# A change to a kernel

A Trainium2 kernel in Tile. Each change is traced through the code before it is run; then its result is given, and at the end why.

## The inputs

The reference program's inputs, by name, type and shape:

~~~text
x: float32 [16, 64, 256]
ctx_768: float32 [16, 1024, 192]
L0_xattn_Wq: float32 [256, 256]
L0_xattn_bq: float32 [256]
L0_xattn_Wk: float32 [256, 192]
L0_xattn_bk: float32 [256]
L0_xattn_Wv: float32 [256, 192]
L0_xattn_bv: float32 [256]
L0_attn_w_qkv: float32 [256, 768]
L0_attn_ln_w: float32 [256]
L0_attn_w_proj: float32 [256, 256]
L0_ffn_gate_w: float32 [8, 256]
L0_ffn_w1: float32 [8, 256, 704]
L0_ffn_w2: float32 [8, 704, 256]
L0_ffn_w3: float32 [8, 256, 704]
L0_ffn_sw1: float32 [256, 384]
L0_ffn_sw2: float32 [384, 256]
L0_ffn_sw3: float32 [256, 384]
L1_xattn_Wq: float32 [256, 256]
L1_xattn_bq: float32 [256]
L1_xattn_Wkv: float32 [512, 192]
L1_xattn_bkv: float32 [512]
L1_xattn_Wo: float32 [256, 256]
L1_xattn_bo: float32 [256]
L1_attn_attention_mask: int32 [4, 512]
L1_attn_ln_attn_g: float32 [256]
L1_attn_ln_attn_b: float32 [256]
L1_attn_Wq: float32 [256, 256]
L1_attn_bq: float32 [256]
L1_attn_Wk: float32 [256, 256]
L1_attn_bk: float32 [256]
L1_attn_Wv: float32 [256, 256]
L1_attn_bv: float32 [256]
L1_attn_ln_conv_g: float32 [256]
L1_attn_ln_conv_b: float32 [256]
L1_attn_conv_w: float32 [256, 64, 4]
L1_attn_conv_b: float32 [256]
L1_attn_ln_boom_g: float32 [256]
L1_attn_ln_boom_b: float32 [256]
L1_attn_Wb: float32 [1024, 256]
L1_attn_bb: float32 [1024]
L1_attn_Wu: float32 [256, 1024]
L1_attn_bu: float32 [256]
L1_ffn_router_W: float32 [256, 8]
L1_ffn_router_b: float32 [8]
L1_ffn_W1: float32 [8, 256, 1024]
L1_ffn_b1: float32 [8, 1024]
L1_ffn_W2: float32 [8, 1024, 256]
L1_ffn_b2: float32 [8, 256]
L2_xattn_Wq: float32 [256, 512]
L2_xattn_Wk: float32 [192, 512]
L2_xattn_Wv: float32 [192, 512]
L2_xattn_Wo: float32 [512, 256]
L2_xattn_bo: float32 [256]
L2_attn_theta_log: float32 [128]
L2_attn_nu_log: float32 [128]
L2_attn_gamma_log: float32 [128]
L2_attn_B_re: float32 [128, 256]
L2_attn_B_im: float32 [128, 256]
L2_attn_C_re: float32 [256, 128]
L2_attn_C_im: float32 [256, 128]
L2_attn_D: float32 [256]
L2_ffn_Wg: float32 [256, 8]
L2_ffn_bg: float32 [8]
L2_ffn_W1: float32 [8, 256, 1024]
L2_ffn_W2: float32 [8, 256, 1024]
L2_ffn_W3: float32 [8, 1024, 256]
L3_xattn_Wq: float32 [256, 512]
L3_xattn_Wk: float32 [192, 512]
L3_xattn_Wv: float32 [192, 512]
L3_xattn_Wo: float32 [512, 256]
L3_xattn_bo: float32 [256]
L3_attn_in_proj_w: float32 [256, 1024]
L3_attn_conv_w: float32 [512, 1, 3]
L3_attn_conv_b: float32 [512]
L3_attn_x_proj_w: float32 [512, 544]
L3_attn_dt_proj_w: float32 [512, 512]
L3_attn_dt_proj_b: float32 [512]
L3_attn_out_proj_w: float32 [512, 256]
L3_attn_A_log: float32 [512, 16]
L3_attn_D_param: float32 [512]
L3_ffn_k0: bool [512, 1024]
L3_ffn_k1: bool [1024, 1024]
L3_ffn_k2: bool [1024, 256]
L3_ffn_s0: float32 []
L3_ffn_s1: float32 []
L3_ffn_s2: float32 []
~~~

## The kernel

This version passes the check below. Parts that the changes do not touch are left out, as marked.

~~~python
import numpy as np
import concourse.bass as bass
import concourse.tile as tile
from concourse import mybir
from concourse.masks import make_causal_mask, make_identity, make_upper_triangular
F32 = mybir.dt.float32
I32 = mybir.dt.int32
U8 = mybir.dt.uint8
AF = mybir.ActivationFunctionType
ALU = mybir.AluOpType
AX = mybir.AxisListType
PSUM = bass.MemoryType.PSUM
B, S, D = 16, 64, 256
T = B * S
NT = T // 128
KEYS, CD = 1024, 192
HC = CD // 2
NK = KEYS // 128
E = 8
L0_BLOCKS = 2 * T // 128 + E - 1
L1_BLOCKS = T // 128 + E - 1
CAP = 160
# ... lines 23 to 29 left out
class Net:
# ... lines 31 to 34 left out
    def evict(self, out, in_):
        self.flip ^= 1
        if self.flip:
            self.nc.vector.tensor_copy(out, in_)
        else:
            self.nc.scalar.copy(out, in_)
    def mm(self, out, pairs):
        for n, (lhsT, rhs) in enumerate(pairs):
            self.nc.tensor.matmul(
                out, lhsT, rhs, start=n == 0, stop=n == len(pairs) - 1
            )
    def misc(self, shape):
        return self.ps_misc.tile(shape, F32, tag="misc", name="misc")
    def add_to_x(self, i, ps):
        self.nc.vector.tensor_tensor(
            self.xs[:, i, :], self.xs[:, i, :], ps, ALU.add
        )
    def col(self, name, n=0, rows=128):
        at = VEC_AT[name] + n
        return self.vecs[:rows, at : at + 1]
# ... lines 55 to 68 left out
    def carve(self, rows, *shape):
        n = int(np.prod(shape))
        v = self.ring_tile[:rows, self.ring_at : self.ring_at + n]
# ... lines 72 to 78 left out
    def load(self, name, n=None, p=128):
        src = self.a[name] if n is None else self.a[name][n]
        rows, f = src.shape
        c = rows // p
# ... lines 83 to 90 left out
    def load_ctx_weights(self, name, row):
# ... lines 92 to 95 left out
        self.nc.sync.dma_start(w[HC : HC + 1, 1, :], self.a[row])
        return w
    def norm_tile(self, src, eps):
        nc = self.nc
        st = self.small.tile([128, 6], F32, name="ln_st")
        nc.vector.bn_stats(st, src)
        mv = self.small.tile([128, 2], F32, name="ln_mv")
        nc.vector.bn_aggr(mv, st)
        ve = self.small.tile([128, 1], F32, name="ln_ve")
        nc.vector.tensor_scalar(ve, mv[:, 1:2], eps, None, ALU.add)
        rs = self.small.tile([128, 1], F32, name="ln_rs")
        nc.gpsimd.tensor_tensor(rs, ve, self.nhalf, ALU.pow)
        return mv, rs
    def norm(self, src, eps, out, put):
        nc = self.nc
        for i in range(NT):
            mv, rs = self.norm_tile(src[:, i, :], eps)
            o = out(i)
            nc.vector.tensor_scalar(
                o, src[:, i, :], mv[:, 0:1], rs, ALU.subtract, ALU.mult
            )
            put(i, self.transposed(o))
    def transposed(self, o):
        ps = self.misc([128, 2, 128])
        for c in range(2):
            self.nc.tensor.transpose(
                ps[:, c, :], o[:, c * 128 : (c + 1) * 128], self.ident
            )
        return ps
    def norm_x(self):
        self.htok = self.act.tile([128, NT, D], F32, tag="htok", name="htok")
        self.hT = self.act.tile([128, 2, T], F32, tag="hT", name="hT")
        self.norm(
            self.xs, 1e-5, lambda i: self.htok[:, i, :],
            lambda i, ps: self.evict(self.hT[:, :, i * 128 : (i + 1) * 128], ps),
        )
    def more_ctx(self, pool):
        for _ in range(2):
# ... lines 134 to 138 left out
            self.ctxT.append(cT)
            self.ctx.append(ck)
# ... lines 141 to 153 left out
    def exp_rows(self, sc, sums=None):
        nmx = self.small.tile([128, 1], F32, name="nmx")
        self.nc.vector.tensor_reduce(nmx, sc, AX.X, ALU.max, negate=True)
        p = self.lp.tile([128, KEYS], F32, tag="p", bufs=2 if sums is None else 4, name="p")
        self.nc.scalar.activation(p, sc, AF.Exp, bias=nmx, accum_out=sums)
        return p
    def keys_first(self, p):
        pT = self.lp.tile([128, NK, 128], F32, tag="pT", bufs=self.n_pT, name="pT")
        for g in range(2):
            ps = self.lps.tile([128, 4, 128], F32, tag="t", bufs=2, name="ps_t")
            for u in range(4):
                at = (g * 4 + u) * 128
                self.nc.tensor.transpose(ps[:, u, :], p[:, at : at + 128], self.ident)
            if g:
                self.nc.scalar.copy(pT[:, 4:8, :], ps)
            else:
                self.nc.vector.tensor_copy(pT[:, 0:4, :], ps)
        return pT
    def averages(self, o, width):
        r = self.small.tile([128, 1], F32, name="av_r")
        self.nc.vector.reciprocal(r, o[:, CD : CD + 1])
        on = self.lp.tile([128, CD + 1], F32, tag="on", bufs=2, name="on")
        self.nc.vector.tensor_scalar(on[:, :width], o[:, :width], r, None, ALU.mult)
        return on
    def staggered(self, first, second, items):
        held = None
        for x in items:
            got = (x, first(x))
            if held is not None:
                second(*held)
            held = got
        second(*held)
# ... lines 186 to 191 left out
    def L0_xattn(self):
# ... lines 193 to 198 left out
        for half in range(2):
            cols = bass.ts(half, 512)
            for o in range(2):
                ps = self.misc([128, 512])
# ... lines 203 to 207 left out
        for half in range(2):
            cols = bass.ts(half, 512)
            for ch in range(2):
                rows = HC + ch
                ps = self.misc([rows, 512])
                self.mm(ps, [(wk[:, o, ch * HC : ch * HC + rows], qT[:, o, cols]) for o in range(2)])
                self.evict(qp[:rows, ch, cols], ps)
        def first(i):
            ctx = [self.fetch_ctx(2 * i + par) for par in range(2)]
            sc = self.lps.tile([128, KEYS], F32, tag="sc", bufs=2, name="sc")
            for kh in range(2):
                keys = bass.ts(kh, 512)
                for ch in range(2):
                    for par in range(2):
                        b = 2 * i + par
                        nc.tensor.matmul(
                            sc[64 * par : 64 * par + 64, keys], qp[: HC + ch, ch, b * S : (b + 1) * S],
                            ctx[par][0][: HC + ch, ch, keys], start=ch == 0, stop=ch == 1,
                        )
            return ctx, self.exp_rows(sc)
        def second(i, got):
            ctx, p = got
            pT = self.keys_first(p)
            o = self.misc([128, CD + 1])
            for t in range(NK):
                for par in range(2):
                    nc.tensor.matmul(
                        o[64 * par : 64 * par + 64, :], pT[:, t, 64 * par : 64 * par + 64], ctx[par][1][:, t, :],
# ... lines 236 to 238 left out
            ps = self.misc([128, 2, 128])
            nc.tensor.transpose(ps[:HC, 0, :], on[:, :HC], self.ident)
            nc.tensor.transpose(ps[: HC + 1, 1, :], on[:, HC:], self.ident)
            onT = self.lp.tile([HC + 1, 2, 128], F32, tag="onT", bufs=2, name="onT")
            nc.vector.tensor_copy(onT[:HC, 0, :], ps[:HC, 0, :])
            nc.scalar.copy(onT[: HC + 1, 1, :], ps[: HC + 1, 1, :])
            po = self.misc([128, D])
            self.mm(po, [(onT[: HC + ch, ch, :], wv[: HC + ch, ch, :]) for ch in range(2)])
            self.add_to_x(i, po)
        self.staggered(first, second, range(NT))
# ... lines 249 to 256 left out
    def heads64(self):
# ... lines 258 to 260 left out
        for h in range(8):
            rows = slice(64 * (h % 2), 64 * (h % 2) + 64)
            ps = self.misc([HC, 2, D])
            for ch in range(2):
                self.mm(ps[:, ch, :], [(wvT[rows, h // 2, ch * HC : (ch + 1) * HC], wo[rows, h // 2, :])])
            self.evict(wvo[:, :, h, :], ps)
        self.norm_x()
        hT = self.hT
        def queries(i):
            ps = self.misc([128, 4, 128])
# ... lines 271 to 278 left out
            for ch in range(2):
                for r in range(2):
                    rows = slice(64 * r, 64 * r + 64)
                    ps = self.misc([HC, 4, 2, S])
                    for hp in range(4):
                        self.mm(
                            ps[:, hp].rearrange("p b q -> p (b q)"),
                            [(wkT[rows, hp, ch * HC : (ch + 1) * HC], qT[rows, hp, :])],
                        )
                    to = qp[:, ch].rearrange("p b (hp r) q -> p r hp b q", r=2)[:, r]
                    self.evict(to, ps)
            return qp
        state = {}
        def first(x):
            i, par, hp = x
            if not par and not hp:
                state["qp"] = queries(i)
                state["onT"] = self.lp.tile([HC, 2, 8, 2, S], F32, tag="onT", bufs=2, name="onT")
            if not hp:
                state["ctx"] = self.fetch_ctx(2 * i + par)
            qp, ctx = state["qp"], state["ctx"]
            sc = self.lps.tile([128, KEYS], F32, tag="sc", bufs=2, name="sc")
            for kh in range(2):
                keys = bass.ts(kh, 512)
                self.mm(
                    sc[:, keys],
                    [
                        (
                            qp[:, ch, par, 2 * hp : 2 * hp + 2, :].rearrange("p h q -> p (h q)"),
                            ctx[0][:HC, ch, keys],
                        )
                        for ch in range(2)
                    ],
                )
            return ctx[1], self.exp_rows(sc), state["onT"]
        def second(x, got):
            i, par, hp = x
            ck, p, onT = got
            pT = self.keys_first(p)
            o = self.misc([128, CD + 1])
            self.mm(o, [(pT[:, t, :], ck[:, t, :]) for t in range(NK)])
            on = self.averages(o, CD)
            ps = self.misc([HC, 2, 2, S])
            for ch in range(2):
                nc.tensor.transpose(
                    ps[:, ch].rearrange("p h q -> p (h q)"), on[:, ch * HC : (ch + 1) * HC], self.ident
                )
            self.evict(onT[:, :, 2 * hp : 2 * hp + 2, par, :], ps)
            if par and hp == 3:
                po = self.misc([128, D])
                self.mm(
                    po,
                    [
                        (onT[:, ch, h].rearrange("p b q -> p (b q)"), wvo[:, ch, h, :])
                        for h in range(8)
                        for ch in range(2)
                    ]
                    + [(self.ones[:1, :], bo)],
                )
                self.add_to_x(i, po)
        self.staggered(
# ... lines 340 to 366 stand in the diff
    def L0_attn(self):
        nc = self.nc
        wqkv, wproj = self.pack()
        self.nc.sync.dma_start(
            self.hs.rearrange("(n p) d -> p n d", p=128),
            self.zero.unsqueeze(1).to_broadcast([128, SLOTS // 128, D]),
        )
        self.norm_x()
        hT = self.hT
        lw = self.lp.tile([128, 2, 2], F32, name="lw")
        for c in range(2):
# ... lines 378 to 385 stand in the diff
            self.mm(ps.rearrange("p a b -> p (a b)"), [(hT[:, c, cols], wqkv[:, c, :512]) for c in range(2)])
            sq = self.lp.tile([128, D], F32, tag="sq", bufs=2, name="sq")
            ss = self.small.tile([128, 2], F32, name="ss")
            for j in range(2):
                nc.scalar.activation(sq, ps[:, j, :], AF.Square, accum_out=ss[:, j : j + 1])
            nc.vector.tensor_scalar(ss, ss, 1.0 / D, 1e-6, ALU.mult, ALU.add)
            rr = self.small.tile([128, 2], F32, name="rr")
            nc.gpsimd.tensor_tensor(rr, ss, self.nhalf.to_broadcast([128, 2]), ALU.pow)
            qk = self.lp.tile([128, 2, D], F32, tag="qk", bufs=2, name="qk")
            for j in range(2):
# ... lines 396 to 402 stand in the diff
                    nc.tensor.transpose(pt[:, j, c, :], qk[:, j, c * 128 : (c + 1) * 128], self.ident)
            for c in range(2):
                for h in range(2):
                    nc.vector.tensor_scalar(
                        qs[:, c, 2 * i : 2 * i + 2, h, :], pt[:, 0, c, :].rearrange("p (b s) -> p b s", s=S),
# ... lines 408 to 460 stand in the diff
            self.load("L1x_WqT"), self.load_ctx_weights("L1x_WkT", "L1x_bk"),
            self.load_ctx_weights("L1x_WvT", "L1x_bv"), self.load("L1x_WoT"), self.load_row("L1x_bo"),
        )
# ... lines 464 to 481 stand in the diff
            for o in range(2):
                ps = self.misc([128, 512])
                self.mm(ps, [(wq[:, c, o * 128 : (o + 1) * 128], self.hT[:, c, cols]) for c in range(2)])
                for h in range(2):
                    nc.vector.tensor_scalar(
                        qs[:, o, half * 8 : half * 8 + 8, h, :], ps.rearrange("p (b s) -> p b s", s=S),
                        self.col("L1x_bq", o), self.pair4[:, h : h + 1], ALU.add, ALU.mult,
                    )
        kv = {}
        def keys_values(b):
            cT, _ = self.fetch_ctx(b, tokens=False)
            kT = self.lp.tile([128, 2, KEYS], F32, tag="kT", bufs=2, name="kT")
            v = self.lp.tile([128, NK, D], F32, tag="v", bufs=3, name="v")
            kv[b] = kT, v
            def keys(o, kh):
                at = bass.ts(kh, 512)
                ps = self.misc([128, 512])
                self.mm(
                    ps, [(wk[: HC + ch, ch, o * 128 : (o + 1) * 128], cT[: HC + ch, ch, at]) for ch in range(2)]
                )
                self.evict(kT[:, o, at], ps)
            def values(g):
                ps = self.misc([128, 2, D])
                for u in range(2):
                    at = slice((2 * g + u) * 128, (2 * g + u + 1) * 128)
                    self.mm(ps[:, u, :], [(cT[: HC + ch, ch, at], wv[: HC + ch, ch, :]) for ch in range(2)])
                self.evict(v[:, 2 * g : 2 * g + 2, :], ps)
            return [(lambda o=o, kh=kh: keys(o, kh)) for o in range(2) for kh in range(2)], [
                lambda g=g: values(g) for g in range(4)
            ]
        def scores(b, g, sums):
            kT = kv[b][0]
            sc = [self.lps.tile([128, KEYS], F32, tag="sc", bufs=2, name="sc") for _ in range(2)]
            c = g // 2
            for kh in range(2):
                at = bass.ts(kh, 512)
                for u in range(2):
                    rows = slice(32 * ((2 * g + u) % 4), 32 * ((2 * g + u) % 4) + 32)
                    self.mm(sc[u][:, at], [(qs[rows, c, b].rearrange("p h q -> p (h q)"), kT[rows, c, at])])
            return [self.exp_rows(sc[u], sums[:, 2 * g + u : 2 * g + u + 1]) for u in range(2)]
        def averages(b, g, pT, o):
            v = kv[b][1]
            for t in range(NK):
                for u in range(2):
                    n = 2 * g + u
                    j = n % 4
                    nc.tensor.matmul(
                        o[32 * j : 32 * j + 32, n // 4, :], v[:, t, 32 * n : 32 * n + 32], pT[u][:, t, :],
                        start=t == 0, stop=t == NK - 1,
                    )
        def weigh(b, o, sums, yT):
            r8 = self.lp.tile([128, 8], F32, tag="r8", bufs=2, name="r8")
            nc.vector.reciprocal(r8, sums)
            pr = self.misc([8, 128])
            nc.tensor.transpose(pr, r8, self.ident)
            rT = self.lp.tile([8, 128], F32, tag="rT", bufs=2, name="rT")
            nc.vector.tensor_copy(rT, pr)
            ps = self.misc([128, 2, S])
            for c in range(2):
                self.mm(ps[:, c, :], [(sel[:, h, c, :], rT[:, 64 * h : 64 * h + 64]) for h in range(2)])
            ym = self.lp.tile([128, 2, S], F32, tag="ym", bufs=2, name="ym")
            nc.vector.tensor_scalar(ym, o[:, :, :S], own[:, 0:1], None, ALU.mult)
            nc.vector.scalar_tensor_tensor(ym, o[:, :, S:], own[:, 1:2], ym, ALU.mult, ALU.add)
            par = b % 2
            nc.vector.tensor_tensor(yT[:, :, 64 * par : 64 * par + 64], ym, ps, ALU.mult)
        def project(i, yT):
            po = self.misc([128, D])
            self.mm(po, [(yT[:, c, :], wo[:, c, :]) for c in range(2)] + [(self.ones[:1, :], bo)])
            self.add_to_x(i, po)
        with self.tc.manual_schedule(engines={mybir.EngineType.PE}):
# ... lines 552 to 558 left out
            for b in range(B + 1):
                if b < B:
                    sums = self.lp.tile([128, 8], F32, tag="sums", bufs=3, name="sums")
                if b + 1 < B:
                    more = keys_values(b + 1)
                for g in range(4):
                    now = None
                    pT = []
                    if held is not None:
                        hb, hg, p, hs = held
                        pT.append(self.keys_first(p[0]))
                        if hg == 0:
                            state["o"] = self.misc([128, 2, 128])
                    if b + 1 < B:
                        more[1][g]()
                    if held is not None:
                        pT.append(self.keys_first(p[1]))
                    if b < B:
                        now = (b, g, scores(b, g, sums), sums)
                    if b + 1 < B:
                        more[0][g]()
                    if held is not None:
                        averages(hb, hg, pT, state["o"])
                    if ready is not None:
                        project(*ready)
                        ready = None
                    if held is not None and hg == 3:
                        if hb % 2 == 0:
                            state["yT"] = self.lp.tile([128, 2, 128], F32, tag="yT", bufs=2, name="yT")
                        weigh(hb, state["o"], hs, state["yT"])
                        if hb % 2:
                            ready = (hb // 2, state["yT"])
                    held = now
            if ready is not None:
                project(*ready)
    def gate_logits(self, w, row=None):
        ps = self.misc([128, NT, E])
        for i in range(NT):
            self.mm(
                ps[:, i, :],
                [(self.hT[:, c, i * 128 : (i + 1) * 128], w[:, c, :]) for c in range(2)]
                + ([] if row is None else [(self.ones[:1, :], row)]),
# ... lines 601 to 603 left out
        return self.lp.tile([128, NT, E], F32, name=name)
    def over_experts(self, x, op, name):
        r = self.lp.tile([128, NT], F32, name=name)
        self.nc.vector.tensor_reduce(r, x, AX.X, op)
        return r, r.unsqueeze(2).to_broadcast([128, NT, E])
    def gate_softmax(self, ps):
        nc = self.nc
        _, mx = self.over_experts(ps, ALU.max, "g_mx")
        p = self.gate("g_p")
        nc.vector.tensor_tensor(p, ps, mx, ALU.subtract)
        nc.scalar.activation(p, p, AF.Exp)
        r, _ = self.over_experts(p, ALU.add, "g_sum")
        nc.vector.reciprocal(r, r)
        nc.vector.tensor_tensor(p, p, r.unsqueeze(2).to_broadcast([128, NT, E]), ALU.mult)
        return p
    def first_largest(self, x, name):
        nc = self.nc
        _, mx = self.over_experts(x, ALU.max, f"{name}_mx")
        m = self.gate(f"{name}_m")
        nc.vector.tensor_tensor(m, x, mx, ALU.is_equal)
        nc.vector.tensor_tensor(m, m, self.down8.unsqueeze(1).to_broadcast([128, NT, E]), ALU.mult)
        _, at = self.over_experts(m, ALU.max, f"{name}_at")
        nc.vector.tensor_tensor(m, m, at, ALU.is_equal)
# ... lines 627 to 633 left out
        both = self.gate("t_both")
# ... lines 635 to 641 left out
    def L0_block(self, j):
        w = self.lp.tile([128, 4 * 704], F32, tag="wa", bufs=3, name="wa")
        self.gather_rows(w, self.a["L0f_w13"], self.rows[:, j : j + 1])
        w2 = self.lp.tile([128, 6 * D], F32, tag="wb", bufs=3, name="wb")
        self.gather_rows(w2, self.a["L0f_w2r"], self.rows[:, j : j + 1])
        return w.rearrange("p (u c f) -> p u c f", u=2, c=2), w2.rearrange("p (m f) -> p m f", f=D)
    def swiglu(self, w1, w3, w2, hidden, add):
        nc = self.nc
        sizes = [min(128, hidden - m * 128) for m in range((hidden + 127) // 128)]
        for half in range(2):
            cols = bass.ts(half, 512)
            hid = self.lp.tile([128, 3, 512], F32, tag="hid", bufs=2, name="hid")
            for m, n in enumerate(sizes):
                at = slice(m * 128, m * 128 + n)
                pg = self.lps.tile([128, 512], F32, tag="gu", bufs=4, name="pg")
                self.mm(pg[:n], [(w1[:, c, at], self.hT[:, c, cols]) for c in range(2)])
                pu = self.lps.tile([128, 512], F32, tag="gu", bufs=4, name="pu")
# ... lines 659 to 662 left out
            for t in range(4):
                po = self.lps.tile([128, D], F32, tag="o", bufs=2, name="po")
                self.mm(po, [(hid[:n, m, t * 128 : (t + 1) * 128], w2[:n, m, :]) for m, n in enumerate(sizes)])
                add(half * 4 + t, po)
    def L0_ffn(self):
# ... lines 668 to 671 left out
        masks, both = self.two_largest(p)
        self.scattered = []
        place, count = self.ranks(both)
        first, self.rows = self.blocks(count, L0_BLOCKS)
        at, gates = [], []
        for k, m in enumerate(masks):
            at.append(self.slots_of(m, place, first, f"s{k}"))
# ... lines 679 to 681 left out
            gates.append(self.over_experts(g, ALU.add, f"g_{k}")[0])
        self.swiglu(sw1, sw3, sw2, 384, self.add_to_x)
        sizes = [128] * 5 + [64]
        for j in range(L0_BLOCKS):
# ... lines 686 to 688 left out
            for m2 in range(3):
                ps = self.lps.tile([128, 2, 2, 128], F32, tag="gu", bufs=4, name="gu")
# ... lines 691 to 703 left out
            po = self.lps.tile([128, D], F32, tag="o", bufs=2, name="po")
            self.mm(po, [(hid[:n, m, :], w2[:n, m, :]) for m, n in enumerate(sizes)])
            self.block_out(j, po)
# ... lines 707 to 712 left out
    def ranks(self, mask):
        nc = self.nc
        before = self.lp.tile([128, NT + 1, E], F32, name="before")
# ... lines 716 to 718 left out
        ps = self.misc([128, NT + 1, E])
        def flat(x):
            return x.rearrange("p i e -> p (i e)")
        self.mm(flat(ps[:, :NT, :]), [(self.upto, flat(mask)), (self.ones, flat(before[:, :NT, :]))])
        self.mm(ps[:, NT, :], [(self.ones, before[:, NT, :])])
# ... lines 724 to 728 left out
    def blocks(self, count, n_blocks):
# ... lines 730 to 732 left out
        nc.vector.tensor_scalar(nb, nb, 0.49609375, 12582912.0, ALU.subtract, ALU.add)
        nc.vector.tensor_scalar(nb, nb, 12582912.0, None, ALU.subtract)
        end = self.lp.tile([128, E], F32, name="end")
        nc.vector.tensor_tensor_scan(end, self.ones[:, :E], nb, 0.0, ALU.mult, ALU.add)
        first = self.lp.tile([128, E], F32, name="first")
        nc.vector.tensor_tensor(first, end, nb, ALU.subtract)
        nc.vector.tensor_scalar(first, first, 128.0, 1.0, ALU.mult, ALU.subtract)
        past = self.lp.tile([128, n_blocks, E], F32, name="past")
        nc.vector.tensor_tensor(
            past, self.steps[:, :n_blocks].unsqueeze(2).to_broadcast([128, n_blocks, E]),
            end.unsqueeze(1).to_broadcast([128, n_blocks, E]), ALU.is_ge,
        )
        of = self.lp.tile([128, n_blocks], F32, name="of")
        nc.vector.tensor_reduce(of, past, AX.X, ALU.add)
        nc.vector.tensor_scalar(of, of, E - 1.0, 128.0, ALU.min, ALU.mult)
        rows = self.lp.tile([128, n_blocks], I32, name="rows")
        nc.vector.tensor_scalar(rows, of, self.lane, None, ALU.add)
        return first, rows
    def slots_of(self, mask, place, first, name):
        nc = self.nc
        t = self.gate(f"{name}_t")
        nc.vector.tensor_tensor(t, place, first.unsqueeze(1).to_broadcast([128, NT, E]), ALU.add)
        nc.vector.tensor_tensor(t, t, mask, ALU.mult)
        r, _ = self.over_experts(t, ALU.add, f"{name}_r")
        at = self.lp.tile([128, NT], I32, name=f"{name}_at32")
        nc.vector.tensor_copy(at, r)
        return at
    def scatter(self, at, group):
        for i in range(NT):
# ... lines 762 to 766 left out
            self.scattered.append(ins.ins.name)
    def read_slots(self, out, rows):
        ins = self.nc.sync.dma_start(out, self.hs[rows, :])
# ... lines 770 to 780 left out
    def block_tokens(self, j):
        hb = self.lp.tile([128, D], F32, tag="hb", bufs=3, name="hb")
        self.read_slots(hb, slice(j * 128, (j + 1) * 128))
        dT = self.lp.tile([128, 2, 128], F32, tag="dT", bufs=2, name="dT")
        self.evict(dT, self.transposed(hb))
        return dT
    def block_out(self, j, po):
        yb = self.lp.tile([128, D], F32, tag="yb", bufs=3, name="yb")
        self.nc.scalar.copy(yb, po)
        self.nc.scalar.dma_start(self.ys[j * 128 : (j + 1) * 128, :], yb)
    def pack_L1_gate(self):
        self.slot()
        w, row = self.load("L1f_rW"), self.load_row("L1f_rb")
        b2 = self.carve(E, D)
        self.nc.sync.dma_start(b2, self.a["L1f_b2"])
        return w, row, b2
    def L1_block(self, j):
        w = self.lp.tile([128, 2 * 1024 + 8], F32, tag="wa", bufs=3, name="wa")
        self.gather_rows(w, self.a["L1f_W1b"], self.rows[:, j : j + 1])
        w2 = self.lp.tile([128, 8 * D], F32, tag="wb", bufs=3, name="wb")
        self.gather_rows(w2, self.a["L1f_W2r"], self.rows[:, j : j + 1])
# ... lines 802 to 805 left out
    def L1_ffn(self):
# ... lines 807 to 813 left out
        first, self.rows = self.blocks(count, L1_BLOCKS)
        at = self.slots_of(mask, place, first, "s1")
# ... lines 816 to 818 left out
        g, _ = self.over_experts(gates, ALU.add, "g_top")
        for i in range(NT):
            pg = self.misc([E, 128])
            nc.tensor.transpose(pg, gates[:, i, :], self.ident)
            gT = self.lp.tile([E, 128], F32, tag="gT", bufs=2, name="gT")
            self.evict(gT, pg)
            po = self.misc([128, D])
            self.mm(po, [(gT, b2)])
            self.add_to_x(i, po)
        for j in range(L1_BLOCKS):
# ... lines 829 to 831 left out
            for m4 in range(2):
                ph = self.lps.tile([128, 4, 128], F32, tag="h", bufs=3, name="ph")
# ... lines 834 to 842 left out
            po = self.lps.tile([128, D], F32, tag="o", bufs=2, name="po")
            self.mm(po, [(hid[:, m, :], w2[:, m, :]) for m in range(8)])
            self.block_out(j, po)
# ... lines 846 to 856 left out
    def L2_ffn(self):
# ... lines 858 to 862 left out
        masks, both = self.two_largest(lg)
        self.scattered = []
        place, _ = self.ranks(both)
        first = self.lp.tile([128, E], F32, name="first")
        nc.vector.tensor_scalar(first, self.steps[:, :E], float(CAP), 1.0, ALU.mult, ALU.subtract)
        late = self.gate("late")
        nc.vector.tensor_scalar(late, place, float(CAP), None, ALU.is_gt)
        at, back = [], []
        for k, m in enumerate(masks):
            t = self.gate("l2_t")
            nc.vector.tensor_tensor(t, late, m, ALU.mult)
            out, _ = self.over_experts(t, ALU.add, f"l2_late{k}")
            nc.vector.tensor_tensor(t, place, first.unsqueeze(1).to_broadcast([128, NT, E]), ALU.add)
            nc.vector.tensor_tensor(t, t, m, ALU.mult)
            slot, _ = self.over_experts(t, ALU.add, f"l2_slot{k}")
# ... lines 878 to 881 left out
            nc.vector.scalar_tensor_tensor(r, self.token, float(E * CAP + k * T), out, ALU.add, ALU.mult)
            at.append(self.lp.tile([128, NT], I32, name=f"l2_at{k}"))
            nc.vector.tensor_tensor(at[k], r, inside, ALU.add)
            back.append(self.lp.tile([128, NT], I32, name=f"l2_back{k}"))
            nc.vector.scalar_tensor_tensor(back[k], out, float(E * CAP), inside, ALU.mult, ALU.add)
            self.scatter(at[k], "L2f")
        _, mx = self.over_experts(lg, ALU.max, "g_mx")
        w = self.gate("g_w")
        nc.vector.tensor_tensor(w, lg, mx, ALU.subtract)
        nc.scalar.activation(w, w, AF.Exp)
        nc.vector.tensor_tensor(w, w, both, ALU.mult)
        r, _ = self.over_experts(w, ALU.add, "g_sum")
        nc.vector.reciprocal(r, r)
        nc.vector.tensor_tensor(w, w, r.unsqueeze(2).to_broadcast([128, NT, E]), ALU.mult)
        gates = []
        for k, m in enumerate(masks):
            t = self.gate("l2_t")
            nc.vector.tensor_tensor(t, w, m, ALU.mult)
            gates.append(self.over_experts(t, ALU.add, f"g_{k}")[0])
        nc.sync.dma_start(self.ys[E * CAP : E * CAP + 128, :], self.zero)
        for e in range(E):
            w1, w2, w3 = self.pack()
            dT = self.lp.tile([128, 2, CAP], F32, tag="dT", bufs=2, name="dT")
            for s0, n in L2_CUTS:
                hb = self.lp.tile([n, D], F32, tag=f"hb{n}", bufs=2, name="hb")
                self.read_slots(hb, slice(e * CAP + s0, e * CAP + s0 + n))
                ps = self.misc([128, 2, 128])
                for c in range(2):
                    nc.tensor.transpose(ps[:, c, :n], hb[:, c * 128 : (c + 1) * 128], self.ident[:n, :n])
                self.evict(dT[:, :, s0 : s0 + n], ps[:, :, :n])
            hid = self.lp.tile([128, 8, CAP], F32, tag="hid", bufs=2, name="hid")
            for m in range(8):
                ps = self.lps.tile([128, 2, CAP], F32, tag="gu", bufs=2, name="gu")
# ... lines 915 to 919 left out
            yT = self.lp.tile([128, 2, CAP], F32, tag="yT", bufs=2, name="yT")
            ps = self.lps.tile([128, 2, CAP], F32, tag="o", bufs=2, name="po")
            for c in range(2):
                self.mm(ps[:, c, :], [(w3[:, m, c * 128 : (c + 1) * 128], hid[:, m, :]) for m in range(8)])
            self.evict(yT, ps)
            for s0, n in L2_CUTS:
                pr = self.lps.tile([128, 2, 128], F32, tag="t", bufs=2, name="pr")
                for c in range(2):
                    nc.tensor.transpose(pr[:n, c, :], yT[:, c, s0 : s0 + n], self.ident)
# ... lines 929 to 945 left out
    def L1_attn(self):
# ... lines 947 to 1023 left out
        for half in range(2):
# ... lines 1025 to 1030 left out
            for t in range(4):
                po = self.misc([128, D])
# ... lines 1033 to 1044 left out
    def L2_attn(self):
# ... lines 1046 to 1050 left out
        at = VEC_AT["L2a_logs"]
# ... lines 1052 to 1091 left out
        for half in range(2):
# ... lines 1093 to 1119 left out
            for t in range(4):
# ... lines 1121 to 1124 left out
                po = self.misc([128, D])
# ... lines 1126 to 1133 left out
    def L3_attn(self):
# ... lines 1135 to 1164 left out
        dr = big.tile([128, 4, T], F32, tag="D", bufs=1, name="dr")
# ... lines 1166 to 1189 left out
        du = big.tile([128, 4, T], F32, tag="D", bufs=1, name="du")
# ... lines 1191 to 1193 left out
        at = VEC_AT["L3a_A"]
# ... lines 1195 to 1205 left out
        with self.tc.tile_pool(name="ps_ssm", bufs=1, space=PSUM, reuse_waits="tile") as pss:
            for half in range(2):
# ... lines 1208 to 1236 left out
                for t in range(4):
                    i = half * 4 + t
                    po = self.misc([128, D])
# ... lines 1240 to 1243 left out
        got, at = [], 0
# ... lines 1245 to 1250 left out
    def L3_ffn(self):
# ... lines 1252 to 1261 left out
        sc = self.lp.tile([128, 3], F32, name="sc")
# ... lines 1263 to 1270 left out
        for half in range(2):
# ... lines 1272 to 1282 left out
            for t in range(4):
                i = half * 4 + t
                po = self.misc([128, D])
# ... lines 1286 to 1289 left out
    def constants(self, pool):
        nc = self.nc
        self.ident = pool.tile([128, 128], F32, name="ident")
# ... lines 1293 to 1295 left out
        self.ones = pool.tile([128, 128], F32, name="ones")
        nc.vector.memset(self.ones, 1.0)
        self.one = self.ones[:, :1]
        self.nhalf = pool.tile([128, 1], F32, name="nhalf")
        nc.vector.memset(self.nhalf, -0.5)
        self.causal = pool.tile([128, S], F32, name="causal")
# ... lines 1302 to 1306 left out
        def iota(name, n, base, step):
            t = pool.tile([128, n], F32, name=name)
            nc.gpsimd.iota(
                t, pattern=[[step, n]], base=base, channel_multiplier=0, allow_small_or_imprecise_dtypes=True
            )
            return t
        self.steps = iota("steps", S, 0, 1)
        self.lane = pool.tile([128, 1], F32, name="lane")
# ... lines 1315 to 1326 left out
        nc.gpsimd.iota(pi, pattern=[[0, 1]], base=0, channel_multiplier=1)
        nc.vector.tensor_scalar(pi, pi, 4, 1, ALU.logical_shift_right, ALU.bitwise_and)
        self.pair4 = pool.tile([128, 2], F32, name="pair4")
# ... lines 1330 to 1355 left out
        self.loaded, self.at, self.ctx_n = {}, 0, 0
# ... lines 1357 to 1367 left out
            tc.tile_pool(name="small", bufs=4) as self.small,
# ... lines 1369 to 1401 left out
def arrange(i):
    def cols(v):
        return v.reshape(-1, 128).T
    def row(v):
# ... lines 1406 to 1414 left out
        at = slice(64 * (g % 2), 64 * (g % 2) + 64)
# ... lines 1416 to 1488 left out
~~~

## The check

Each version is built for the chip and then run in the instruction-level simulator with its race detector on. The run must end, and the outputs must be finite and agree with the reference within bounds. A version can fail by a data race, a semaphore race, a deadlock, NaN or inf, wrong values, a read of memory that it has not written, or a refusal by the build. The simulator fills memory that was never written with NaN and refuses most reads of bytes that still belong to an earlier tile. Tile gives a tile its slot at its first write; tiles of one tag take their slots in the order in which the code first writes them, while other ready work may be reordered; a deadlock over slots is found when the kernel is built.

## Change 1, to the kernel above

~~~diff
--- before.py
+++ after.py
@@ -340,27 +340,21 @@
             first, second,
             [(i, par, hp) for i in range(NT) for par in range(2) for hp in range(4)],
         )
-    def heads16_out(self, o, y, par):
-        nc = self.nc
-        r = self.small.tile([128, 8], F32, name="h16_r")
-        nc.vector.reciprocal(r, o[:, :, 32])
-        to = y[64 * par : 64 * par + 64, :].rearrange("p (n h d) -> p n h d", h=2, d=16)
+    def pair_masks(self):
+        nc = self.nc
+        of = self.lp.tile([8, 2, 128], I32, name="of")
+        nc.gpsimd.iota(of, pattern=[[128, 2], [1, 128]], base=0, channel_multiplier=0)
+        nc.vector.tensor_scalar(of, of, 4, None, ALU.logical_shift_right)
+        head = self.lp.tile([8, 2, 128], F32, name="head")
+        nc.vector.tensor_copy(head, of)
+        mine = self.lp.tile([8, 2], F32, name="mine")
+        sel = self.lp.tile([8, 2, 2, 128], F32, name="sel")
         for h in range(2):
-            rows = slice(64 * h, 64 * h + 64)
-            nc.vector.tensor_tensor(
-                to[:, :, h, :], o[rows, :, 16 * h : 16 * h + 16],
-                r[rows].unsqueeze(2).to_broadcast([64, 8, 16]), ALU.mult,
-            )
-    def project(self, i, y, w, row=None):
-        yT = self.lp.tile([128, 2, 128], F32, tag="yT", bufs=2, name="yT")
-        self.evict(yT, self.transposed(y))
-        po = self.misc([128, D])
-        self.mm(
-            po,
-            [(yT[:, c, :], w[:, c, :]) for c in range(2)]
-            + ([] if row is None else [(self.ones[:1, :], row)]),
-        )
-        self.add_to_x(i, po)
+            nc.vector.tensor_scalar(mine[:, h : h + 1], self.lane[:8], 2.0, float(h), ALU.mult, ALU.add)
+            nc.vector.tensor_scalar(sel[:, h], head, mine[:, h : h + 1], None, ALU.is_equal)
+        own = self.lp.tile([128, 2], F32, name="own")
+        nc.vector.tensor_scalar(own, self.pair4, 4.0, None, ALU.mult)
+        return sel, own
     def pack_L0_attn(self):
         self.slot()
         return self.load("L0a_wqkv"), self.load("L0a_wproj")
@@ -378,8 +372,8 @@
             nc.vector.tensor_scalar(lw[:, c, :], self.pair4, self.col("L0a_lnw", c), None, ALU.mult)
         qs = self.lp.tile([128, 2, B, 2, S], F32, name="qs")
         kT = self.lp.tile([128, 2, T], F32, name="kT")
-        v = self.lp.tile([128, NT, 8, 33], F32, name="v")
-        nc.gpsimd.memset(v[:, :, :, 32:33], 1.0)
+        v = self.lp.tile([128, NT, D], F32, name="v")
+        sel, own = self.pair_masks()
         for i in range(NT):
             cols = slice(i * 128, (i + 1) * 128)
             ps = self.misc([128, 2, D])
@@ -396,7 +390,7 @@
                 nc.vector.tensor_scalar(qk[:, j, :], ps[:, j, :], rr[:, j : j + 1], None, ALU.mult)
             pv = self.misc([128, D])
             self.mm(pv, [(hT[:, c, cols], wqkv[:, c, 512:]) for c in range(2)])
-            nc.scalar.copy(v[:, i, :, :32], pv.rearrange("p (n d) -> p n d", d=32))
+            nc.scalar.copy(v[:, i, :], pv)
             pt = self.lps.tile([128, 2, 2, 128], F32, tag="t", bufs=2, name="pt")
             for j in range(2):
                 for c in range(2):
@@ -408,53 +402,89 @@
                         lw[:, c, h : h + 1], None, ALU.mult,
                     )
                 nc.vector.tensor_scalar(kT[:, c, cols], pt[:, 1, c, :], self.col("L0a_lnw", c), None, ALU.mult)
+        sums = {}
         def first(x):
-            g, j = x
-            rows = slice(32 * j, 32 * j + 32)
-            sc = self.lps.tile([128, 2, 4, S], F32, tag="sc", bufs=2, name="sc")
+            g, jp = x
+            if not jp:
+                sums[g] = self.lp.tile([128, 4, 8], F32, tag="sums", bufs=2, name="sums")
+            sc = [self.lps.tile([128, 2, 4, S], F32, tag="sc", bufs=2, name="sc") for _ in range(2)]
             for c in range(2):
                 for bl in range(4):
                     b = 4 * g + bl
-                    self.mm(
-                        sc[:, c, bl, :],
-                        [(qs[rows, c, b].rearrange("p h q -> p (h q)"), kT[rows, c, b * S : (b + 1) * S])],
-                    )
-            sm = self.lp.tile([128, 8, S], F32, tag="sm", bufs=2, name="sm")
-            nc.vector.tensor_tensor(
-                sm, sc.rearrange("p c b k -> p (c b) k"),
-                self.causal.unsqueeze(1).to_broadcast([128, 8, S]), ALU.add,
-            )
-            mx = self.small.tile([128, 8], F32, name="mx8")
-            nc.vector.tensor_reduce(mx, sm, AX.X, ALU.max)
-            nc.gpsimd.tensor_tensor(sm, sm, mx.unsqueeze(2).to_broadcast([128, 8, S]), ALU.subtract)
-            p = self.lp.tile([128, 2, 4, S], F32, tag="p16", bufs=2, name="p16")
-            nc.scalar.activation(p.rearrange("p c b k -> p (c b) k"), sm, AF.Exp)
-            return p
-        pTs = {}
+                    for u in range(2):
+                        rows = slice(64 * jp + 32 * u, 64 * jp + 32 * u + 32)
+                        self.mm(
+                            sc[u][:, c, bl, :],
+                            [(qs[rows, c, b].rearrange("p h q -> p (h q)"), kT[rows, c, b * S : (b + 1) * S])],
+                        )
+            ps = []
+            for u in range(2):
+                sm = self.lp.tile([128, 8, S], F32, tag="sm", bufs=3, name="sm")
+                nc.vector.tensor_tensor(
+                    sm, sc[u].rearrange("p c b k -> p (c b) k"),
+                    self.causal.unsqueeze(1).to_broadcast([128, 8, S]), ALU.add,
+                )
+                mx = self.small.tile([128, 8], F32, name="mx8")
+                nc.vector.tensor_reduce(mx, sm, AX.X, ALU.max)
+                nc.gpsimd.tensor_tensor(sm, sm, mx.unsqueeze(2).to_broadcast([128, 8, S]), ALU.subtract)
+                p = self.lp.tile([128, 2, 4, S], F32, tag="p16", bufs=4, name="p16")
+                nc.scalar.activation(p.rearrange("p c b k -> p (c b) k"), sm, AF.Exp)
+                to = sums[g].rearrange("p b (c j) -> p j c b", j=4)[:, 2 * jp + u]
+                nc.vector.tensor_reduce(to, p, AX.X, ALU.add)
+                ps.append(p)
+            return ps
+        os = {}
         def second(x, p):
-            g, j = x
-            ps = self.lps.tile([128, 2, 2, 128], F32, tag="t", bufs=2, name="pt")
-            for c in range(2):
-                for t in range(2):
-                    nc.tensor.transpose(
-                        ps[:, c, t, :], p[:, c, 2 * t : 2 * t + 2, :].rearrange("p b k -> p (b k)"), self.ident
-                    )
-            pT = self.lp.tile([128, 2, 2, 128], F32, tag="p16T", bufs=5, name="p16T")
-            self.evict(pT, ps)
-            pTs[j] = pT
-            if j < 3:
+            g, jp = x
+            if not jp:
+                os[g] = [self.lps.tile([128, 2, 2, 128], F32, tag="o", bufs=2, name="o") for _ in range(2)]
+            pT = []
+            for u in range(2):
+                ps = self.lps.tile([128, 2, 2, 128], F32, tag="t", bufs=2, name="pt")
+                for c in range(2):
+                    for t in range(2):
+                        nc.tensor.transpose(
+                            ps[:, c, t, :], p[u][:, c, 2 * t : 2 * t + 2, :].rearrange("p b k -> p (b k)"), self.ident
+                        )
+                pT.append(self.lp.tile([128, 2, 2, 128], F32, tag="p16T", bufs=4, name="p16T"))
+                self.evict(pT[u], ps)
+            for t in range(2):
+                for c in range(2):
+                    for par in range(2):
+                        rows = slice(64 * par, 64 * par + 64)
+                        for u in range(2):
+                            j = 2 * jp + u
+                            n = 4 * c + j
+                            nc.tensor.matmul(
+                                os[g][t][32 * j : 32 * j + 32, par, c, :],
+                                v[rows, 2 * g + t, 32 * n : 32 * n + 32], pT[u][rows, c, t, :], start=True, stop=True,
+                            )
+            if not jp:
                 return
             for t in range(2):
                 i = 2 * g + t
-                y = self.lp.tile([128, D], F32, tag="y", bufs=2, name="y")
+                o = os[g][t]
+                r = self.lp.tile([128, 2, 8], F32, tag="r", bufs=2, name="r")
+                nc.vector.reciprocal(r, sums[g][:, 2 * t : 2 * t + 2, :])
+                pr = self.misc([8, 2, 128])
                 for par in range(2):
-                    rows = slice(64 * par, 64 * par + 64)
-                    o = self.lps.tile([128, 8, 33], F32, tag="o", bufs=2, name="o")
-                    for n in range(8):
-                        self.mm(o[:, n, :], [(pTs[n % 4][rows, n // 4, t, :], v[rows, i, n, :])])
-                    self.heads16_out(o, y, par)
-                self.project(i, y, wproj)
-        self.staggered(first, second, [(g, j) for g in range(4) for j in range(4)])
+                    nc.tensor.transpose(pr[:, par, :], r[:, par, :], self.ident)
+                rT = self.lp.tile([8, 2, 128], F32, tag="rT", bufs=2, name="rT")
+                nc.vector.tensor_copy(rT, pr)
+                ps = self.misc([128, 2, 2, S])
+                for c in range(2):
+                    self.mm(ps[:, c], [(sel[:, h, c, :], rT[:, :, 64 * h : 64 * h + 64]) for h in range(2)])
+                ym = self.lp.tile([128, 2, 2, S], F32, tag="ym", bufs=2, name="ym")
+                nc.vector.tensor_scalar(ym, o[:, :, :, :S], own[:, 0:1], None, ALU.mult)
+                nc.vector.scalar_tensor_tensor(ym, o[:, :, :, S:], own[:, 1:2], ym, ALU.mult, ALU.add)
+                yT = self.lp.tile([128, 2, 128], F32, tag="yT", bufs=2, name="yT")
+                nc.vector.tensor_tensor(
+                    yT.rearrange("p c (b q) -> p c b q", q=S), ym.rearrange("p b c q -> p c b q"), ps, ALU.mult
+                )
+                po = self.misc([128, D])
+                self.mm(po, [(yT[:, c, :], wproj[:, c, :]) for c in range(2)])
+                self.add_to_x(i, po)
+        self.staggered(first, second, [(g, jp) for g in range(4) for jp in range(2)])
     def pack_L1_xattn(self):
         self.slot()
         return (
@@ -464,18 +494,7 @@
     def L1_xattn(self):
         nc = self.nc
         wq, wk, wv, wo, bo = self.pack()
-        of = self.lp.tile([8, 2, 128], I32, name="of")
-        nc.gpsimd.iota(of, pattern=[[128, 2], [1, 128]], base=0, channel_multiplier=0)
-        nc.vector.tensor_scalar(of, of, 4, None, ALU.logical_shift_right)
-        head = self.lp.tile([8, 2, 128], F32, name="head")
-        nc.vector.tensor_copy(head, of)
-        mine = self.lp.tile([8, 2], F32, name="mine")
-        sel = self.lp.tile([8, 2, 2, 128], F32, name="sel")
-        for h in range(2):
-            nc.vector.tensor_scalar(mine[:, h : h + 1], self.lane[:8], 2.0, float(h), ALU.mult, ALU.add)
-            nc.vector.tensor_scalar(sel[:, h], head, mine[:, h : h + 1], None, ALU.is_equal)
-        own = self.lp.tile([128, 2], F32, name="own")
-        nc.vector.tensor_scalar(own, self.pair4, 4.0, None, ALU.mult)
+        sel, own = self.pair_masks()
         qs = self.lp.tile([128, 2, B, 2, S], F32, name="qs")
         def queries(half):
             cols = bass.ts(half, 512)
~~~

### Trace

1. The diff, hunk by hunk.
- Hunk 1: `heads16_out` and the method `project` go. `pair_masks` is added, holding the `sel`/`own` code formerly inside `L1_xattn` (`lp` tiles `of`, `head`, `mine`, `sel`, `own`).
- Hunk 2: `v` becomes `[128, NT, D]` without the ones column and its memset. `L0_attn` calls `pair_masks`.
- Hunk 3: the copy of `pv` fills `v[:, i, :]`.
- Hunk 4: `first` handles two values of `j` per call (`jp`, `u`), with two PSUM `sc` tiles, `sm` bufs 3, `p16` bufs 4 and a new `sums` tile. `second` writes PSUM tiles `os[g][t]` (tag `o`, bufs 2) by transposed matmuls, then normalises through `r`, `pr`, `rT`, `ps`, `ym`, `yT`, `po`.
- Hunk 5: `L1_xattn` calls `pair_masks`.

2. Removed and moved code. The `project` in `L1_xattn` is a local function and stays. Whether a left-out layer calls `self.project` or `self.heads16_out` is not printed. `pair_masks` reads `self.lane` and `self.pair4`, both allocated in `constants`, and writes `of`, `head`, `mine`, `sel`, `own` before returning them. Both `h` columns of `mine` and `sel` are written in its loop. `v[:, i, :]` is written for all 8 tiles before `staggered` starts, and nothing reads a ones column any more.

3. PSUM space in `L0_attn`. Per partition: `t` is 2·2·128·4 = 2048 B, `sc` is 2·4·64·4 = 2048 B, `o` is now 2·2·128·4 = 2048 B. Before, `o` was 8·33·4 = 1056 B, padded to one bank. Three tags × 2 bufs = 6 banks in both versions. The `misc` tiles in `second` are `pr` 1024 B, `ps` 1024 B, `po` 1024 B, each within one bank. The bank count is unchanged.

4. Score matmuls. For `jp=0`: `u=0` gives rows 0:32, `u=1` rows 32:64. For `jp=1`: rows 64:96 and 96:128. Can two row tiles write one bank back to back? Each `u` writes its own tile `sc[u]`, and two live tiles have separate banks, so consecutive matmuls from different row tiles land in different banks. Both `sc` tiles are read and released inside the same `first`, so 2 slots suffice.

5. SBUF slots under `staggered`. The order is first(0,0), first(0,1), second(0,0), first(1,0), second(0,1), first(1,1), and so on.
- `p16`: two calls of `first` are outstanding, 2 tiles each, 4 in all; bufs 4 holds them.
- `sums`: `sums[1]` is first written in first(1,0), before second(0,1) reads `sums[0]`; 2 live, bufs 2. `sums[2]` comes in first(2,0), after second(0,1) has read `sums[0]`.
- `os[g]`: two tiles from second(g,0) to second(g,1); `os[g+1]` is first written in second(g+1,0), after both are read. Two slots, no cycle.
- `misc`: `pr` is released by the copy to `rT` and `ps` by the `yT` multiply, each before the next one is needed.

6. `sums` indexing. `to = sums[g].rearrange("p b (c j) -> p j c b", j=4)[:, 2 * jp + u]` has shape [128, c, b], matching the reduce of `p` [128, 2, 4, S] over keys. Column `4c + j` equals `n`. Values j = 0, 1 come from `jp=0` and 2, 3 from `jp=1`, so all 8 columns are written before the reciprocal in second(g,1). Each sum contains exp(0) = 1, so `r` is finite.

7. Normalising values. `rT[n, par, (h q)]` is the transpose of `r`. `sel[n, h, c, f]` is 1 where (128c + f) >> 4 = 2n + h. Feature f = 32j + 16h + d of chunk c gives 8c + 2j + h, so n = 4c + j, as required. `ps[f, c, par, q]` gets the right reciprocal, in one two-matmul group per `c`, finished before the next `start`. `ym` has order (par, c, q), and its view `"p b c q -> p c b q"` matches `ps` and the view of `yT`. Each vector instruction takes one PSUM input: `o` in the two `ym` lines, `ps` in the `yT` line. The moving operand `rT[:, :, 64h : 64h + 64]` is 128 columns wide, on 8 partitions like `sel`.

8. The new value matmuls. The operands are `v[rows, 2 * g + t, 32 * n : 32 * n + 32]` and `pT[u][rows, c, t, :]` with `rows = slice(64 * par, 64 * par + 64)`. The output is `os[g][t][32 * j : 32 * j + 32, par, c, :]`. Run for g=0, jp=0, t=0, all into the one bank of `os[0][0]`:
- c=0, par=0, u=0: rows 0:64, partitions 0:32, columns 0:128.
- c=0, par=0, u=1: rows 0:64, partitions 32:64, columns 0:128.
- c=0, par=1, u=0: rows 64:128, partitions 0:32, columns 256:384.
- c=0, par=1, u=1: rows 64:128, partitions 32:64, columns 256:384.
- c=1, par=0, u=0: rows 0:64 again, partitions 0:32, columns 128:256.

The last trip, g=3, jp=1, t=1, repeats this on partitions 64:128 of `os[3][1]`. Every matmul has `start=True, stop=True`, so nothing accumulates and the cleared written-bits do no harm. Over both `jp`, all four quadrants and all 512 columns are written before `ym` reads them.

9. Do these writes collide? The first and third matmuls come from different row tiles (rows 0:64 and rows 64:128) and write the same bank and the same quadrant 0:32, with one instruction between them. The Trainium skill, "PSUM — Partial Sum Buffer", states that different row tiles cannot access one PSUM bank at the same time, that software must synchronise them, and that two such writes into one bank and quadrant raise the collision error. The Trainium skill, "TensorE: Matmul & The Clock Gate", states that matmuls in distinct row groups run concurrently, starting a few nanoseconds apart, though they start and end in program order. A 128-column matmul lasts far longer than that gap, so program order alone leaves them overlapping.

10. Does any line order them? Both matmuls are on TensorE and write disjoint columns of one tile. Tile gives two TensorE instructions queue order only, which does not cover row tiles sharing a bank. All inputs, both `pT[u]` and `v`, are ready before the loop begins, so no wait falls between `par=0` and `par=1`. The removed code allocated `o = self.lps.tile([128, 8, 33], ...)` inside `for par`, one tile and bank per row tile; that separation left with it. The `averages` of `L1_xattn` shares a bank only across column tiles, with all 128 rows, which is a different case.

11. Weighing. Space, slots, shapes, first writes and arithmetic close in steps 2 to 8. One fault remains: writes from two row tiles into one bank and quadrant of `os[g][t]`, present on every schedule and first met in second(0,0), at the step from `par=0` to `par=1`. The forecast is a failure reported as a PSUM bank conflict between unordered TensorE writes, a data race; a refusal at build for the same pair is the less likely form.

Verdict before the run: it fails with a data race (chance of passing: 14 in 100).

### Result

The version failed with a data race.

~~~text
PsumBankConflict: PSUM bank conflict (core 0): PE WRITE(o_1223) and the earlier PE WRITE(o_1223) both use PSUM bank 6, partitions 0-31, and nothing orders them: the earlier instruction is PE instruction #459 and engine PE is only synchronized with PE instructions through #456. PSUM collision: two Tensor Engine matmuls from different row tiles (stationary operands at SBUF partitions 0 and 64, tiling mode 64x32) write the same PSUM bank quadrant (partitions 0-31 and 0-31) without ordering. The PE array runs different row tiles of one tiling mode concurrently; on trn2 this is NRT error 1004 (PSUM_COLLISION) at 4 or more fp32 columns per matmul and silently wrong sums at 1-2 columns.
Prior Instruction I-1239 :  PE Matmult wait:S[DVE_49]>=229 out=[dt.float32@o_1223_set:[[512, 32], [1, 128]]] in=[dt.float32@p16T_1230_set:[[512, 64], [1, 128]], dt.float32@v_916_set:[[2048, 64], [1, 32]]] start_tensor_calc=True stop_tensor_calc=True tile_size=(64, 32) tile_position=(0, 0) 
Current Instruction I-1241 :  PE Matmult out=[dt.float32@o_1223_set+256:[[512, 32], [1, 128]]] in=[dt.float32@p16T_1230_set+32768:[[512, 64], [1, 128]], dt.float32@v_916_set+131072:[[2048, 64], [1, 32]]] start_tensor_calc=True stop_tensor_calc=True tile_size=(64, 32) tile_position=(64, 0) 
~~~

## Trying a fix

Step 9 found this: prior I-1239 at `tile_position=(0, 0)` and current I-1241 at `(64, 0)` write o_1223, bank 6, partitions 0-31. In this loop each row tile can be given its own bank; indexing `os[g]` by `par`, with `t` inside, supplies it using the same two tiles.

~~~diff
--- before.py
+++ after.py
@@ -457,5 +457,5 @@
                             n = 4 * c + j
                             nc.tensor.matmul(
-                                os[g][t][32 * j : 32 * j + 32, par, c, :],
+                                os[g][par][32 * j : 32 * j + 32, t, c, :],
                                 v[rows, 2 * g + t, 32 * n : 32 * n + 32], pT[u][rows, c, t, :], start=True, stop=True,
                             )
@@ -464,5 +464,4 @@
             for t in range(2):
                 i = 2 * g + t
-                o = os[g][t]
                 r = self.lp.tile([128, 2, 8], F32, tag="r", bufs=2, name="r")
                 nc.vector.reciprocal(r, sums[g][:, 2 * t : 2 * t + 2, :])
@@ -476,6 +475,10 @@
                     self.mm(ps[:, c], [(sel[:, h, c, :], rT[:, :, 64 * h : 64 * h + 64]) for h in range(2)])
                 ym = self.lp.tile([128, 2, 2, S], F32, tag="ym", bufs=2, name="ym")
-                nc.vector.tensor_scalar(ym, o[:, :, :, :S], own[:, 0:1], None, ALU.mult)
-                nc.vector.scalar_tensor_tensor(ym, o[:, :, :, S:], own[:, 1:2], ym, ALU.mult, ALU.add)
+                for par in range(2):
+                    o = os[g][par][:, t]
+                    nc.vector.tensor_scalar(ym[:, par], o[:, :, :S], own[:, 0:1], None, ALU.mult)
+                    nc.vector.scalar_tensor_tensor(
+                        ym[:, par], o[:, :, S:], own[:, 1:2], ym[:, par], ALU.mult, ALU.add
+                    )
                 yT = self.lp.tile([128, 2, 128], F32, tag="yT", bufs=2, name="yT")
                 nc.vector.tensor_tensor(
~~~

Rows 0:64 now write only `os[g][0]` and rows 64:128 only `os[g][1]`, two live tiles in separate banks. Each still holds 2·2·128 floats, 2048 B, so the bank count stands. Both tiles are now read on both trips of `t`, but all their matmuls come earlier and the next `g` waits for those reads. Both halves of `ym` are written before `yT`. A later fault that the first conflict hid is the main risk; a pass is likely. Chance of passing: 88 in 100.

The patched version passed the check.

The run confirms that the fault is gone and that no second fault lay behind it in the simulator; the patched version was not run on a chip. The patch cures the fault and keeps the whole change. The `ym` lines for `t=0` now read banks that also take the matmuls of `t=1`, so they wait for those too.

## Why change 1 failed

The rule is in the Trainium skill, "PSUM — Partial Sum Buffer": different row tiles may not access one bank at once, and software must order them. The earlier kernel allocated `o` inside `for par`, one tile and bank per row tile. A chip would be harmed: the message and that page give error 1004 at 4 or more fp32 columns, and these matmuls write 128 (not run on a chip).

The trace in hindsight. Step 9 decided it, naming the first and third matmuls of step 8, the pair that the message reports. The result settles step 11's doubt: the simulator reported the conflict, the build did not refuse. Step 10's conclusion that nothing orders them holds for this pair, since PE is only synchronized with PE instructions through #456 and the earlier write is #459. Its ground, that all inputs "are ready before the loop begins", is not borne out: I-1239, the loop's first matmul, itself carries `wait:S[DVE_49]>=229`, which comes before the pair and orders nothing between its two writes. Step 2 left unprinted callers of `self.project` and `self.heads16_out` open; the version built and the patched version passed, so none is reached.

To carry over. When a change merges matmul outputs into one PSUM tile, list each matmul's operand start partition and output quadrant, and check that no two row tiles of one tiling mode write the same bank and quadrant without a wait or an explicit drain that orders one write after the other. Choosing between separate live PSUM tiles by the row-tile variable, as `os[g][par]` does, gives each row tile its own bank.
